# A change to a kernel

A Trainium2 kernel in Tile for eight cores. Each change is traced through the code before it is run; then its result is given, and at the end why.

## The kernel

This version passes the check below.

~~~python
import math
from concourse import bass, mybir
from concourse.libnrt import (
    PhysicalAddress,
    get_dma_mask_from_physical,
    logical_to_physical_core_id,
)
BF = mybir.dt.bfloat16
F32 = mybir.dt.float32
ALU = mybir.AluOpType
ACT = mybir.ActivationFunctionType
AX = mybir.AxisListType
def input_shard_spec():
    return {}
def kernel(tc, ins, outs):
    nc = tc.nc
    out = outs[0]
    x = ins["x"].rearrange("b c h w -> c b (h w)")
    with (
        tc.tile_pool(name="const", bufs=1) as cp,
        tc.tile_pool(name="work", bufs=1) as wp,
        tc.tile_pool(name="psc", bufs=4, space=bass.MemoryType.PSUM) as pc,
        tc.tile_pool(name="psm", bufs=3, space=bass.MemoryType.PSUM) as pm,
        tc.tile_pool(name="psy", bufs=1, space=bass.MemoryType.PSUM) as py,
    ):
        def cbank(dt=F32):
            return pc.tile([128, 512 if dt == F32 else 1024], dt, tag="c", name="c")
        def mbank():
            return pm.tile([128, 512], F32, tag="m", name="m")
        def wt(shape, dt, name):
            return wp.tile(shape, dt, name=name)
        def load(eng, name, shape, src, dt=BF):
            t = cp.tile(shape, dt, name=name)
            eng.dma_start(out=t[:], in_=src)
            return t
        pid = nc.vector.partition_id()
        nc.scalar.preload_act_table_set("natural_log_exp_and_others")
        xh = [cp.tile([128, 4, 256], BF, name=f"xh{i}") for i in range(2)]
        wq = load(nc.sync, "wq", [64, 128], ins["L0_conv_wq"][:, :])
        wk = load(nc.scalar, "wk", [64, 128], ins["L0_conv_wk"][:, :])
        nc.gpsimd.dma_start(out=xh[0][:], in_=x[:, 0:4, :])
        nc.sync.dma_start(out=xh[1][:], in_=x[:, 4:8, :])
        bq = load(nc.scalar, "bq", [64, 1], ins["L0_conv_bq"].rearrange("(p o) -> p o", o=1))
        wkm = load(nc.scalar, "wkm", [128, 1], ins["L0_conv_wkm"].rearrange("o c -> c o"))
        wv = load(nc.sync, "wv", [128, 128], ins["L0_conv_wv"][:, :])
        gam = load(nc.sync, "gam", [128, 1], ins["L0_conv_gamma"][:].partition_broadcast(128))
        ident = cp.tile([128, 128], BF, name="ident")
        nc.vector.memset(ident[:], 1.0)
        nc.gpsimd.affine_select(out=ident[:], in_=ident[:], compare_op=ALU.is_equal, fill=0.0,
                                base=0, pattern=[[-1, 128]], channel_multiplier=1)
        aw, ab = {}, {}
        for n in ("q", "k", "v", "out"):
            aw[n] = load(nc.sync, f"{n}_w", [128, 128], ins[f"L1_attn_{n}_w"][:, :])
        for n in ("q", "k", "v"):
            ab[n] = load(nc.gpsimd, f"{n}_b", [128, 1], ins[f"L1_attn_{n}_b"].rearrange("(p o) -> p o", o=1))
        ob = load(nc.gpsimd, "out_b", [1, 128], ins["L1_attn_out_b"].rearrange("(o p) -> o p", o=1))
        rw = load(nc.gpsimd, "rw", [128, 8], ins["L1_ffn_router_w"][:, :])
        w1 = load(nc.sync, "w1", [128, 8, 256], ins["L1_ffn_w1"].rearrange("e d f -> d e f"))
        w3 = load(nc.sync, "w3", [128, 8, 256], ins["L1_ffn_w3"].rearrange("e d f -> d e f"))
        w2 = load(nc.sync, "w2", [128, 8, 2, 128], ins["L1_ffn_w2"].rearrange("e (p j) d -> p e j d", j=2))
        every = [cp.tile([128, 8, 128], BF, name=f"every{i}") for i in range(2)]
        for i in range(2):
            nc.vector.memset(every[i][:], 0.0)
        with tc.collective(replica_groups=[list(range(8))], shared_outs=[every[0][:], every[1][:]], sems=2) as cc:
            blk = cp.tile([128, 128], BF, name="blk")
            nc.vector.memset(blk[:], 1.0)
            b3 = blk[:].rearrange("p (h d) -> p h d", d=16)
            nc.gpsimd.affine_select(out=b3, in_=b3, compare_op=ALU.is_ge, fill=0.0, base=0,
                                    pattern=[[-16, 8], [0, 16]], channel_multiplier=1)
            nc.gpsimd.affine_select(out=b3, in_=b3, compare_op=ALU.is_ge, fill=0.0, base=15,
                                    pattern=[[16, 8], [0, 16]], channel_multiplier=-1)
            wd = cp.tile([128, 8, 128], BF, name="wd")
            for d in range(8):
                nc.gpsimd.tensor_scalar(wd[:, d, :], blk[:], math.cos(math.pi / 16 * d), 1.0, ALU.mult, ALU.mult)
            identh = cp.tile([128, 128], BF, name="identh")
            nc.gpsimd.tensor_scalar(identh[:], ident[:], 0.5, 1.0, ALU.mult, ALU.mult)
            identf = cp.tile([128, 128], F32, name="identf")
            nc.gpsimd.tensor_copy(identf[:], ident[:])
            ones = cp.tile([1, 128], BF, name="ones")
            nc.vector.memset(ones[:], 1.0)
            eps5 = cp.tile([128, 1], F32, name="eps5")
            nc.vector.memset(eps5[:], 1e-5)
            mhalf = cp.tile([128, 1], F32, name="mhalf")
            nc.vector.memset(mhalf[:], -0.5)
            kpad = cp.tile([128, 352], BF, name="kpad")
            vpad = cp.tile([128, 352], BF, name="vpad")
            nc.vector.memset(kpad[:, 0:96], 0.0)
            nc.vector.memset(vpad[:, 0:96], 0.0)
            mt_ps = cbank()
            nc.tensor.matmul(mt_ps[:, 0:128], lhsT=wq[:], rhs=wk[:], start=True, stop=True)
            nc.tensor.matmul(mt_ps[:, 128:129], lhsT=wk[:], rhs=bq[:], start=True, stop=True)
            mt = cp.tile([128, 128], BF, name="mt")
            nc.vector.tensor_scalar_mul(mt[:], mt_ps[:, 0:128], 0.125)
            u = cp.tile([128, 1], F32, name="u")
            nc.vector.scalar_tensor_tensor(u[:], mt_ps[:, 128:129], 0.125, wkm[:], ALU.mult, ALU.add)
            gamf = cp.tile([128, 1], F32, name="gamf")
            nc.vector.tensor_copy(gamf[:], gam[:])
            wvT = cp.tile([128, 128], BF, name="wvT")
            awT = cp.tile([128, 4, 128], BF, name="awT")
            abf = cp.tile([128, 3], F32, name="abf")
            rwf = cp.tile([128, 8], F32, name="rwf")
            def prep_wv():
                ps = cbank(BF)
                nc.tensor.transpose(ps[:, 0:128], wv[:], ident[:])
                nc.vector.tensor_scalar_mul(wvT[:], ps[:, 0:128], gamf[:])
            def prep_attn():
                ps = cbank(BF)
                for i, n in enumerate(("q", "k", "v", "out")):
                    nc.tensor.transpose(ps[:, i * 128:(i + 1) * 128], aw[n][:], ident[:])
                nc.scalar.copy(awT[:].rearrange("p a b -> p (a b)"), ps[:, 0:512])
                for i, n in enumerate(("q", "k", "v")):
                    nc.gpsimd.tensor_copy(abf[:, i:i + 1], ab[n][:])
                nc.gpsimd.tensor_copy(rwf[:], rw[:])
            def rstd_act(var, tag):
                ln = wt([128, 1], F32, f"ln{tag}")
                r = wt([128, 1], F32, f"rstd{tag}")
                nc.scalar.activation(ln[:], var, ACT.Ln, bias=eps5[:])
                nc.scalar.activation(r[:], ln[:], ACT.Exp, scale=-0.5)
                return r
            def rstd_pool(var, tag):
                ve = wt([128, 1], F32, f"ve{tag}")
                r = wt([128, 1], F32, f"rstd{tag}")
                nc.vector.tensor_scalar_add(ve[:], var, 1e-5)
                nc.gpsimd.tensor_tensor(r[:], ve[:], mhalf[:], ALU.pow)
                return r
            def stats(src, tag):
                st = wt([128, 6], F32, f"st{tag}")
                mv = wt([128, 2], F32, f"mv{tag}")
                nc.vector.bn_stats(st[:], src)
                nc.vector.bn_aggr(mv[:], st[:])
                return mv
            X1, X2, X2T, CMB = {}, {}, {}, {}
            def l0(h):
                xs = xh[h]
                xo = wt([128, 4, 32], BF, f"xo{h}")
                nc.vector.tensor_copy(xo[:], xs[:, :, bass.ds(pid * 32, 32)])
                xof = xo[:].rearrange("p b m -> p (b m)")
                g_ps = cbank()
                nc.tensor.matmul(g_ps[:, 0:128], lhsT=mt[:], rhs=xof, start=True, stop=True)
                g = wt([128, 128], BF, f"g{h}")
                nc.vector.tensor_scalar_add(g[:], g_ps[:, 0:128], u[:])
                sim = cbank()
                for j in range(4):
                    nc.tensor.matmul(sim[32 * j:32 * j + 32, 0:256], lhsT=g[:, j * 32:(j + 1) * 32], rhs=xs[:, j, :],
                                     start=True, stop=True)
                nmax = wt([128, 1], F32, f"nmax{h}")
                nc.vector.tensor_reduce(nmax[:], sim[:, 0:256], axis=AX.X, op=ALU.max, negate=True)
                P = wt([128, 256], BF, f"P{h}")
                ssum = wt([128, 1], F32, f"ssum{h}")
                nc.scalar.activation(P[:], sim[:, 0:256], ACT.Exp, bias=nmax[:], accum_out=ssum[:])
                rs = wt([128, 1], F32, f"rs{h}")
                nc.vector.reciprocal(rs[:], ssum[:])
                if h == 0:
                    prep_wv()
                vT = wt([128, 4, 2, 128], BF, f"vT{h}")
                for p in range(2):
                    v_ps = cbank()
                    for i in range(4):
                        j, hh = divmod(p * 4 + i, 2)
                        nc.tensor.matmul(v_ps[:, i * 128:(i + 1) * 128], lhsT=xs[:, j, hh * 128:(hh + 1) * 128],
                                         rhs=wvT[:], start=True, stop=True)
                    dst = vT[:, 2 * p:2 * p + 2, :, :].rearrange("p a h o -> p (a h o)")
                    if p:
                        nc.vector.tensor_copy(dst, v_ps[:])
                    else:
                        nc.scalar.copy(dst, v_ps[:])
                xT_ps = cbank(BF)
                nc.tensor.transpose(xT_ps[:, 0:128], xof, ident[:])
                xT = wt([128, 128], BF, f"xT{h}")
                nc.scalar.copy(xT[:], xT_ps[:, 0:128])
                pt_ps = cbank(BF)
                for i in range(2):
                    nc.tensor.transpose(pt_ps[:, i * 128:(i + 1) * 128], P[:, i * 128:(i + 1) * 128], ident[:])
                PT = wt([128, 2, 128], BF, f"PT{h}")
                nc.vector.tensor_copy(PT[:].rearrange("p a b -> p (a b)"), pt_ps[:, 0:256])
                av = cbank()
                for j in range(4):
                    for i in range(2):
                        nc.tensor.matmul(av[32 * j:32 * j + 32, 0:128], lhsT=PT[:, i, 32 * j:32 * j + 32],
                                         rhs=vT[:, j, i, :], start=(i == 0), stop=(i == 1))
                x1 = wt([128, 128], F32, f"x1{h}")
                nc.vector.scalar_tensor_tensor(x1[:], av[:, 0:128], rs[:], xT[:], ALU.mult, ALU.add)
                X1[h] = x1
            def attn(h):
                x1 = X1[h]
                mv = stats(x1[:], f"a{h}")
                r = rstd_act(mv[:, 1:2], f"a{h}")
                xn = wt([128, 128], BF, f"xn{h}")
                nc.vector.tensor_scalar(xn[:], x1[:], mv[:, 0:1], r[:], ALU.subtract, ALU.mult)
                t_ps = cbank(BF)
                nc.tensor.transpose(t_ps[:, 0:128], xn[:], ident[:])
                lT = wt([128, 128], BF, f"lT{h}")
                nc.vector.tensor_copy(lT[:], t_ps[:, 0:128])
                if h == 0:
                    prep_attn()
                o = 96 + 128 * h
                q = wt([128, 128], BF, f"q{h}")
                ps = cbank()
                for i in range(3):
                    nc.tensor.matmul(ps[:, i * 128:(i + 1) * 128], lhsT=awT[:, i, :], rhs=lT[:], start=True, stop=True)
                nc.vector.tensor_scalar(q[:], ps[:, 0:128], abf[:, 0:1], 0.0, ALU.add, ALU.max)
                nc.scalar.activation(kpad[:, o:o + 128], ps[:, 128:256], ACT.Relu, bias=abf[:, 1:2])
                nc.scalar.activation(vpad[:, o:o + 128], ps[:, 256:384], ACT.Identity, bias=abf[:, 2:3])
                nd = 4 if h == 0 else 8
                def win(t, r0, n):
                    a = t[:, 32 * r0:32 * r0 + 128]
                    return bass.AP(a.tensor, a.offset, [a.ap[0], [32, n], [1, 128]])
                prod = wt([128, nd, 128], BF, f"prod{h}")
                T = wt([128, nd, 128], BF, f"T{h}")
                qb = q[:].unsqueeze(1).to_broadcast([128, 4, 128])
                for r0 in range(0, nd, 4):
                    nc.vector.tensor_tensor(prod[:, r0:r0 + 4, :], qb, win(kpad, r0, 4), ALU.mult)
                small = cbank()
                for r in range(nd):
                    d = nd - 1 - r
                    nc.tensor.matmul(small[:, 0:8], lhsT=prod[:, r, :], rhs=wd[:, d, ::16], start=(r == 0), stop=(r == nd - 1))
                rd = wt([128, 8], F32, f"rd{h}")
                nc.vector.tensor_scalar_max(rd[:], small[:, 0:8], 1e-6)
                nc.vector.reciprocal(rd[:], rd[:])
                rx = wt([128, 128], F32, f"rx{h}")
                nc.gpsimd.tensor_copy(rx[:].rearrange("p (a b) -> p a b", b=16),
                                      rd[:].unsqueeze(2).to_broadcast([128, 8, 16]))
                rb_ps = cbank()
                nc.tensor.matmul(rb_ps[:, 0:128], lhsT=rx[:], rhs=identf[:],
                                 start=True, stop=True)
                rb = wt([128, 128], F32, f"rb{h}")
                nc.scalar.copy(rb[:], rb_ps[:, 0:128])
                for r0 in range(0, nd, 4):
                    s_ps = cbank()
                    for i in range(4):
                        nc.tensor.matmul(s_ps[:, i * 128:(i + 1) * 128], lhsT=wd[:, nd - 1 - r0 - i, :], rhs=prod[:, r0 + i, :],
                                         start=True, stop=True)
                    nc.vector.tensor_tensor(T[:, r0:r0 + 4, :], s_ps[:].rearrange("p (a b) -> p a b", b=128), win(vpad, r0, 4),
                                            ALU.mult)
                num = cbank()
                for r in range(nd):
                    nc.tensor.matmul(num[:, 0:128], lhsT=ident[:], rhs=T[:, r, :], start=(r == 0), stop=(r == nd - 1))
                att = wt([128, 128], BF, f"att{h}")
                nc.vector.tensor_tensor(att[:], num[:, 0:128], rb[:], ALU.mult)
                ao = cbank()
                nc.tensor.matmul(ao[:, 0:128], lhsT=ones[:], rhs=ob[:], start=True, stop=False)
                nc.tensor.matmul(ao[:, 0:128], lhsT=att[:], rhs=awT[:, 3, :], start=False, stop=True)
                x2 = wt([128, 128], F32, f"x2{h}")
                nc.vector.tensor_tensor(x2[:], ao[:, 0:128], x1[:], ALU.add)
                X2[h] = x2
            def router(h):
                x2 = X2[h]
                mv = stats(x2[:], f"b{h}")
                r = rstd_act(mv[:, 1:2], f"b{h}") if h == 0 else rstd_pool(mv[:, 1:2], f"b{h}")
                xn = wt([128, 128], F32, f"yn{h}")
                nc.vector.tensor_scalar(xn[:], x2[:], mv[:, 0:1], r[:], ALU.subtract, ALU.mult)
                t_ps = cbank()
                nc.tensor.transpose(t_ps[:, 0:128], xn[:], identf[:])
                x2T = wt([128, 128], BF, f"x2T{h}")
                nc.vector.tensor_copy(x2T[:], t_ps[:, 0:128])
                x2Tf = wt([128, 128], F32, f"x2Tf{h}")
                nc.vector.tensor_copy(x2Tf[:], t_ps[:, 0:128])
                X2T[h] = x2T
                lg = cbank()
                nc.tensor.matmul(lg[:, 0:8], lhsT=x2Tf[:], rhs=rwf[:], start=True, stop=True)
                m8 = wt([128, 8], F32, f"m8{h}")
                nc.vector.max(m8[:], lg[:, 0:8])
                nb = wt([128, 1], F32, f"nb{h}")
                nc.vector.tensor_scalar(nb[:], m8[:, 0:1], m8[:, 1:2], -0.5, ALU.add, ALU.mult)
                th = wt([128, 8], F32, f"th{h}")
                nc.scalar.activation(th[:], lg[:, 0:8], ACT.Tanh, bias=nb[:])
                mk = wt([128, 8], F32, f"mk{h}")
                nc.vector.tensor_scalar(mk[:], lg[:, 0:8], m8[:, 1:2], None, ALU.is_ge)
                cmb = wt([128, 8], BF, f"cmb{h}")
                nc.vector.scalar_tensor_tensor(cmb[:], th[:], 1.0, mk[:], ALU.add, ALU.mult)
                CMB[h] = cmb
            Y, XS, MINE = {}, {}, {}
            def combine(h, half):
                if half == 0:
                    XS[h] = wt([128, 8, 128], BF, f"xs{h}")
                cb = mbank()
                for i in range(4):
                    e = half * 4 + i
                    nc.tensor.matmul(cb[:, i * 128:(i + 1) * 128], lhsT=CMB[h][:, e:e + 1].to_broadcast([128, 128]),
                                     rhs=identh[:], start=True, stop=True)
                x2b = X2T[h][:].unsqueeze(1).to_broadcast([128, 4, 128])
                dst = XS[h][:, half * 4:half * 4 + 4, :]
                if half == 0:
                    nc.vector.tensor_tensor(dst, cb[:].rearrange("p (a b) -> p a b", b=128), x2b, ALU.mult)
                else:
                    cs = wt([128, 4, 128], BF, f"cs{h}")
                    nc.scalar.copy(cs[:].rearrange("p a b -> p (a b)"), cb[:])
                    nc.gpsimd.tensor_tensor(dst, cs[:], x2b, ALU.mult)
            def moe_pair(h, p):
                if p == 0:
                    Y[h] = py.tile([128, 512], F32, tag="y", name="y")
                y = Y[h]
                gp = mbank()
                for i in range(2):
                    for j in range(2):
                        nc.tensor.matmul(gp[:, (2 * i + j) * 128:(2 * i + j + 1) * 128], lhsT=w1[:, 2 * p + i, j::2],
                                         rhs=X2T[h][:], start=True, stop=True)
                sg = wt([128, 512], BF, f"sg{h}{p}")
                nc.scalar.activation(sg[:], gp[:], ACT.Silu)
                if p in (0, 1):
                    combine(h, p)
                up = mbank()
                for i in range(2):
                    for j in range(2):
                        nc.tensor.matmul(up[:, (2 * i + j) * 128:(2 * i + j + 1) * 128], lhsT=w3[:, 2 * p + i, j::2],
                                         rhs=XS[h][:, 2 * p + i, :], start=True, stop=True)
                hb = wt([128, 512], BF, f"hb{h}{p}")
                nc.vector.tensor_tensor(hb[:], up[:], sg[:], ALU.mult)
                if p == 0:
                    nc.tensor.matmul(y[:, 0:128], lhsT=X2[h][:], rhs=identf[:], start=True, stop=False)
                for i in range(2):
                    for j in range(2):
                        nc.tensor.matmul(y[:, 0:128], lhsT=w2[:, 2 * p + i, j, :],
                                         rhs=hb[:, (2 * i + j) * 128:(2 * i + j + 1) * 128],
                                         start=False, stop=(p == 3 and i == 1 and j == 1))
            def finish(h):
                MINE[h] = wt([128, 128], BF, f"mine{h}")
                nc.vector.tensor_copy(MINE[h][:], Y[h][:, 0:128])
            def gather(h):
                recv = cc.sems[h]
                for arm in tc.SwitchCoreId([mybir.EngineType.Pool]):
                    rank = arm.logical % 8
                    base = arm.logical - rank
                    def phys(r):
                        return logical_to_physical_core_id(base + r, arm.node_id_4)
                    if rank == 0:
                        cc.wait_entry_barrier(synchronizes=[every[h][:]])
                        n = sum(bin(get_dma_mask_from_physical(phys(r), phys(0))).count("1") for r in range(1, 8))
                        cc.wait_inc(recv, n, acquire=[every[h][:]])
                    else:
                        pa = PhysicalAddress.from_phys(phys(0), node_id=arm.node_id_4)
                        cc.remote_dma(every[h][:, rank, :], MINE[h][:], remote_sem=recv, pid=pa.pnc, routing_id=pa.rid,
                                      dma_engine_mask=get_dma_mask_from_physical(arm.pa.phys, pa.phys))
            od = out.rearrange("b c h w -> c b (h w)")
            def store(h, engs):
                fin = wt([128, 4, 256], BF, f"fin{h}")
                f4 = fin[:].rearrange("p b (r m) -> p b r m", r=8)
                nc.gpsimd.tensor_copy(f4[:, :, 0, :], MINE[h][:].rearrange("p (b m) -> p b m", b=4))
                ev = every[h][:].rearrange("p r (b m) -> p b r m", b=4)
                n = len(engs)
                for i, (ce, de) in enumerate(engs):
                    sl = slice(i * 4 // n, (i + 1) * 4 // n)
                    for b in range(sl.start, sl.stop):
                        cpf = ce.copy if ce is nc.scalar else ce.tensor_copy
                        cpf(f4[:, b, 1:8, :], ev[:, b, 1:8, :])
                    de.dma_start(out=od[:, 4 * h + sl.start:4 * h + sl.stop, :], in_=fin[:, sl, :])
            l0(0)
            attn(0)
            router(0)
            nc.scalar.preload_act_table_set("silu_and_others")
            l0(1)
            attn(1)
            router(1)
            for p in range(4):
                moe_pair(0, p)
            finish(0)
            moe_pair(1, 0)
            moe_pair(1, 1)
            gather(0)
            store(0, [(nc.gpsimd, nc.sync)])
            moe_pair(1, 2)
            moe_pair(1, 3)
            finish(1)
            gather(1)
            store(1, [(nc.vector, nc.sync), (nc.scalar, nc.scalar)])
~~~

## The check

Each version is built for the chip and then run in the instruction-level simulator with its race detector on. The run must end, and the outputs must be finite and agree with the reference within bounds. A version can fail by a data race, a semaphore race, a deadlock, NaN or inf, wrong values, a read of memory that it has not written, or a refusal by the build. The simulator fills memory that was never written with NaN and refuses most reads of bytes that still belong to an earlier tile. Tile gives a tile its slot at its first write; tiles of one tag take their slots in the order in which the code first writes them, while other ready work may be reordered; a deadlock over slots is found when the kernel is built.

## Change 1, to the kernel above

~~~diff
--- before.py
+++ after.py
@@ -19,14 +19,15 @@
     with (
         tc.tile_pool(name="const", bufs=1) as cp,
         tc.tile_pool(name="work", bufs=1) as wp,
-        tc.tile_pool(name="psc", bufs=4, space=bass.MemoryType.PSUM) as pc,
+        tc.tile_pool(name="psa", bufs=2, space=bass.MemoryType.PSUM) as pa_,
+        tc.tile_pool(name="psb", bufs=2, space=bass.MemoryType.PSUM) as pb_,
         tc.tile_pool(name="psm", bufs=3, space=bass.MemoryType.PSUM) as pm,
         tc.tile_pool(name="psy", bufs=1, space=bass.MemoryType.PSUM) as py,
     ):
-        def cbank(dt=F32):
-            return pc.tile([128, 512 if dt == F32 else 1024], dt, tag="c", name="c")
-        def mbank():
-            return pm.tile([128, 512], F32, tag="m", name="m")
+        def cbank(h, dt=F32):
+            return (pa_, pb_)[h].tile([128, 512 if dt == F32 else 1024], dt, tag=f"c{h}", name=f"c{h}")
+        def mbank(dt=F32):
+            return pm.tile([128, 512 if dt == F32 else 1024], dt, tag="m", name="m")
         def wt(shape, dt, name):
             return wp.tile(shape, dt, name=name)
         def load(eng, name, shape, src, dt=BF):
@@ -34,16 +35,16 @@
             eng.dma_start(out=t[:], in_=src)
             return t
         pid = nc.vector.partition_id()
-        nc.scalar.preload_act_table_set("natural_log_exp_and_others")
+        nc.scalar.preload_act_table_set("exp_and_others")
         xh = [cp.tile([128, 4, 256], BF, name=f"xh{i}") for i in range(2)]
-        wq = load(nc.sync, "wq", [64, 128], ins["L0_conv_wq"][:, :])
+        nc.sync.dma_start(out=xh[0][:], in_=x[:, 0:4, :])
         wk = load(nc.scalar, "wk", [64, 128], ins["L0_conv_wk"][:, :])
-        nc.gpsimd.dma_start(out=xh[0][:], in_=x[:, 0:4, :])
+        wq = load(nc.scalar, "wq", [64, 128], ins["L0_conv_wq"][:, :])
+        bq = load(nc.gpsimd, "bq", [64, 1], ins["L0_conv_bq"].rearrange("(p o) -> p o", o=1))
+        wkm = load(nc.gpsimd, "wkm", [128, 1], ins["L0_conv_wkm"].rearrange("o c -> c o"))
+        gam = load(nc.gpsimd, "gam", [128, 1], ins["L0_conv_gamma"][:].partition_broadcast(128))
         nc.sync.dma_start(out=xh[1][:], in_=x[:, 4:8, :])
-        bq = load(nc.scalar, "bq", [64, 1], ins["L0_conv_bq"].rearrange("(p o) -> p o", o=1))
-        wkm = load(nc.scalar, "wkm", [128, 1], ins["L0_conv_wkm"].rearrange("o c -> c o"))
         wv = load(nc.sync, "wv", [128, 128], ins["L0_conv_wv"][:, :])
-        gam = load(nc.sync, "gam", [128, 1], ins["L0_conv_gamma"][:].partition_broadcast(128))
         ident = cp.tile([128, 128], BF, name="ident")
         nc.vector.memset(ident[:], 1.0)
         nc.gpsimd.affine_select(out=ident[:], in_=ident[:], compare_op=ALU.is_equal, fill=0.0,
@@ -54,13 +55,13 @@
         for n in ("q", "k", "v"):
             ab[n] = load(nc.gpsimd, f"{n}_b", [128, 1], ins[f"L1_attn_{n}_b"].rearrange("(p o) -> p o", o=1))
         ob = load(nc.gpsimd, "out_b", [1, 128], ins["L1_attn_out_b"].rearrange("(o p) -> o p", o=1))
-        rw = load(nc.gpsimd, "rw", [128, 8], ins["L1_ffn_router_w"][:, :])
+        rw = load(nc.sync, "rw", [128, 8], ins["L1_ffn_router_w"][:, :])
         w1 = load(nc.sync, "w1", [128, 8, 256], ins["L1_ffn_w1"].rearrange("e d f -> d e f"))
         w3 = load(nc.sync, "w3", [128, 8, 256], ins["L1_ffn_w3"].rearrange("e d f -> d e f"))
         w2 = load(nc.sync, "w2", [128, 8, 2, 128], ins["L1_ffn_w2"].rearrange("e (p j) d -> p e j d", j=2))
         every = [cp.tile([128, 8, 128], BF, name=f"every{i}") for i in range(2)]
         for i in range(2):
-            nc.vector.memset(every[i][:], 0.0)
+            nc.gpsimd.memset(every[i][:], 0.0)
         with tc.collective(replica_groups=[list(range(8))], shared_outs=[every[0][:], every[1][:]], sems=2) as cc:
             blk = cp.tile([128, 128], BF, name="blk")
             nc.vector.memset(blk[:], 1.0)
@@ -78,15 +79,13 @@
             nc.gpsimd.tensor_copy(identf[:], ident[:])
             ones = cp.tile([1, 128], BF, name="ones")
             nc.vector.memset(ones[:], 1.0)
-            eps5 = cp.tile([128, 1], F32, name="eps5")
-            nc.vector.memset(eps5[:], 1e-5)
             mhalf = cp.tile([128, 1], F32, name="mhalf")
             nc.vector.memset(mhalf[:], -0.5)
             kpad = cp.tile([128, 352], BF, name="kpad")
             vpad = cp.tile([128, 352], BF, name="vpad")
             nc.vector.memset(kpad[:, 0:96], 0.0)
             nc.vector.memset(vpad[:, 0:96], 0.0)
-            mt_ps = cbank()
+            mt_ps = mbank()
             nc.tensor.matmul(mt_ps[:, 0:128], lhsT=wq[:], rhs=wk[:], start=True, stop=True)
             nc.tensor.matmul(mt_ps[:, 128:129], lhsT=wk[:], rhs=bq[:], start=True, stop=True)
             mt = cp.tile([128, 128], BF, name="mt")
@@ -100,26 +99,20 @@
             abf = cp.tile([128, 3], F32, name="abf")
             rwf = cp.tile([128, 8], F32, name="rwf")
             def prep_wv():
-                ps = cbank(BF)
+                ps = mbank(BF)
                 nc.tensor.transpose(ps[:, 0:128], wv[:], ident[:])
                 nc.vector.tensor_scalar_mul(wvT[:], ps[:, 0:128], gamf[:])
             def prep_attn():
-                ps = cbank(BF)
+                ps = mbank(BF)
                 for i, n in enumerate(("q", "k", "v", "out")):
                     nc.tensor.transpose(ps[:, i * 128:(i + 1) * 128], aw[n][:], ident[:])
                 nc.scalar.copy(awT[:].rearrange("p a b -> p (a b)"), ps[:, 0:512])
                 for i, n in enumerate(("q", "k", "v")):
                     nc.gpsimd.tensor_copy(abf[:, i:i + 1], ab[n][:])
                 nc.gpsimd.tensor_copy(rwf[:], rw[:])
-            def rstd_act(var, tag):
-                ln = wt([128, 1], F32, f"ln{tag}")
+            def rstd(var, tag):
                 r = wt([128, 1], F32, f"rstd{tag}")
-                nc.scalar.activation(ln[:], var, ACT.Ln, bias=eps5[:])
-                nc.scalar.activation(r[:], ln[:], ACT.Exp, scale=-0.5)
-                return r
-            def rstd_pool(var, tag):
                 ve = wt([128, 1], F32, f"ve{tag}")
-                r = wt([128, 1], F32, f"rstd{tag}")
                 nc.vector.tensor_scalar_add(ve[:], var, 1e-5)
                 nc.gpsimd.tensor_tensor(r[:], ve[:], mhalf[:], ALU.pow)
                 return r
@@ -135,11 +128,11 @@
                 xo = wt([128, 4, 32], BF, f"xo{h}")
                 nc.vector.tensor_copy(xo[:], xs[:, :, bass.ds(pid * 32, 32)])
                 xof = xo[:].rearrange("p b m -> p (b m)")
-                g_ps = cbank()
+                g_ps = cbank(h)
                 nc.tensor.matmul(g_ps[:, 0:128], lhsT=mt[:], rhs=xof, start=True, stop=True)
                 g = wt([128, 128], BF, f"g{h}")
                 nc.vector.tensor_scalar_add(g[:], g_ps[:, 0:128], u[:])
-                sim = cbank()
+                sim = cbank(h)
                 for j in range(4):
                     nc.tensor.matmul(sim[32 * j:32 * j + 32, 0:256], lhsT=g[:, j * 32:(j + 1) * 32], rhs=xs[:, j, :],
                                      start=True, stop=True)
@@ -148,13 +141,16 @@
                 P = wt([128, 256], BF, f"P{h}")
                 ssum = wt([128, 1], F32, f"ssum{h}")
                 nc.scalar.activation(P[:], sim[:, 0:256], ACT.Exp, bias=nmax[:], accum_out=ssum[:])
+                if h == 1:
+                    dummy = wt([128, 1], F32, "dummy")
+                    nc.scalar.activation(dummy[:], ssum[:], ACT.Silu)
                 rs = wt([128, 1], F32, f"rs{h}")
                 nc.vector.reciprocal(rs[:], ssum[:])
                 if h == 0:
                     prep_wv()
                 vT = wt([128, 4, 2, 128], BF, f"vT{h}")
                 for p in range(2):
-                    v_ps = cbank()
+                    v_ps = mbank()
                     for i in range(4):
                         j, hh = divmod(p * 4 + i, 2)
                         nc.tensor.matmul(v_ps[:, i * 128:(i + 1) * 128], lhsT=xs[:, j, hh * 128:(hh + 1) * 128],
@@ -164,16 +160,16 @@
                         nc.vector.tensor_copy(dst, v_ps[:])
                     else:
                         nc.scalar.copy(dst, v_ps[:])
-                xT_ps = cbank(BF)
+                xT_ps = mbank(BF)
                 nc.tensor.transpose(xT_ps[:, 0:128], xof, ident[:])
                 xT = wt([128, 128], BF, f"xT{h}")
                 nc.scalar.copy(xT[:], xT_ps[:, 0:128])
-                pt_ps = cbank(BF)
+                pt_ps = cbank(h, BF)
                 for i in range(2):
                     nc.tensor.transpose(pt_ps[:, i * 128:(i + 1) * 128], P[:, i * 128:(i + 1) * 128], ident[:])
                 PT = wt([128, 2, 128], BF, f"PT{h}")
                 nc.vector.tensor_copy(PT[:].rearrange("p a b -> p (a b)"), pt_ps[:, 0:256])
-                av = cbank()
+                av = cbank(h)
                 for j in range(4):
                     for i in range(2):
                         nc.tensor.matmul(av[32 * j:32 * j + 32, 0:128], lhsT=PT[:, i, 32 * j:32 * j + 32],
@@ -184,10 +180,10 @@
             def attn(h):
                 x1 = X1[h]
                 mv = stats(x1[:], f"a{h}")
-                r = rstd_act(mv[:, 1:2], f"a{h}")
+                r = rstd(mv[:, 1:2], f"a{h}")
                 xn = wt([128, 128], BF, f"xn{h}")
                 nc.vector.tensor_scalar(xn[:], x1[:], mv[:, 0:1], r[:], ALU.subtract, ALU.mult)
-                t_ps = cbank(BF)
+                t_ps = cbank(h, BF)
                 nc.tensor.transpose(t_ps[:, 0:128], xn[:], ident[:])
                 lT = wt([128, 128], BF, f"lT{h}")
                 nc.vector.tensor_copy(lT[:], t_ps[:, 0:128])
@@ -195,7 +191,7 @@
                     prep_attn()
                 o = 96 + 128 * h
                 q = wt([128, 128], BF, f"q{h}")
-                ps = cbank()
+                ps = cbank(h)
                 for i in range(3):
                     nc.tensor.matmul(ps[:, i * 128:(i + 1) * 128], lhsT=awT[:, i, :], rhs=lT[:], start=True, stop=True)
                 nc.vector.tensor_scalar(q[:], ps[:, 0:128], abf[:, 0:1], 0.0, ALU.add, ALU.max)
@@ -210,7 +206,7 @@
                 qb = q[:].unsqueeze(1).to_broadcast([128, 4, 128])
                 for r0 in range(0, nd, 4):
                     nc.vector.tensor_tensor(prod[:, r0:r0 + 4, :], qb, win(kpad, r0, 4), ALU.mult)
-                small = cbank()
+                small = cbank(h)
                 for r in range(nd):
                     d = nd - 1 - r
                     nc.tensor.matmul(small[:, 0:8], lhsT=prod[:, r, :], rhs=wd[:, d, ::16], start=(r == 0), stop=(r == nd - 1))
@@ -220,24 +216,24 @@
                 rx = wt([128, 128], F32, f"rx{h}")
                 nc.gpsimd.tensor_copy(rx[:].rearrange("p (a b) -> p a b", b=16),
                                       rd[:].unsqueeze(2).to_broadcast([128, 8, 16]))
-                rb_ps = cbank()
+                rb_ps = cbank(h)
                 nc.tensor.matmul(rb_ps[:, 0:128], lhsT=rx[:], rhs=identf[:],
                                  start=True, stop=True)
                 rb = wt([128, 128], F32, f"rb{h}")
                 nc.scalar.copy(rb[:], rb_ps[:, 0:128])
                 for r0 in range(0, nd, 4):
-                    s_ps = cbank()
+                    s_ps = cbank(h)
                     for i in range(4):
                         nc.tensor.matmul(s_ps[:, i * 128:(i + 1) * 128], lhsT=wd[:, nd - 1 - r0 - i, :], rhs=prod[:, r0 + i, :],
                                          start=True, stop=True)
                     nc.vector.tensor_tensor(T[:, r0:r0 + 4, :], s_ps[:].rearrange("p (a b) -> p a b", b=128), win(vpad, r0, 4),
                                             ALU.mult)
-                num = cbank()
+                num = cbank(h)
                 for r in range(nd):
                     nc.tensor.matmul(num[:, 0:128], lhsT=ident[:], rhs=T[:, r, :], start=(r == 0), stop=(r == nd - 1))
                 att = wt([128, 128], BF, f"att{h}")
                 nc.vector.tensor_tensor(att[:], num[:, 0:128], rb[:], ALU.mult)
-                ao = cbank()
+                ao = cbank(h)
                 nc.tensor.matmul(ao[:, 0:128], lhsT=ones[:], rhs=ob[:], start=True, stop=False)
                 nc.tensor.matmul(ao[:, 0:128], lhsT=att[:], rhs=awT[:, 3, :], start=False, stop=True)
                 x2 = wt([128, 128], F32, f"x2{h}")
@@ -246,17 +242,17 @@
             def router(h):
                 x2 = X2[h]
                 mv = stats(x2[:], f"b{h}")
-                r = rstd_act(mv[:, 1:2], f"b{h}") if h == 0 else rstd_pool(mv[:, 1:2], f"b{h}")
+                r = rstd(mv[:, 1:2], f"b{h}")
                 xn = wt([128, 128], F32, f"yn{h}")
                 nc.vector.tensor_scalar(xn[:], x2[:], mv[:, 0:1], r[:], ALU.subtract, ALU.mult)
-                t_ps = cbank()
+                t_ps = cbank(h)
                 nc.tensor.transpose(t_ps[:, 0:128], xn[:], identf[:])
                 x2T = wt([128, 128], BF, f"x2T{h}")
                 nc.vector.tensor_copy(x2T[:], t_ps[:, 0:128])
                 x2Tf = wt([128, 128], F32, f"x2Tf{h}")
                 nc.vector.tensor_copy(x2Tf[:], t_ps[:, 0:128])
                 X2T[h] = x2T
-                lg = cbank()
+                lg = cbank(h)
                 nc.tensor.matmul(lg[:, 0:8], lhsT=x2Tf[:], rhs=rwf[:], start=True, stop=True)
                 m8 = wt([128, 8], F32, f"m8{h}")
                 nc.vector.max(m8[:], lg[:, 0:8])
@@ -345,10 +341,9 @@
                         cpf(f4[:, b, 1:8, :], ev[:, b, 1:8, :])
                     de.dma_start(out=od[:, 4 * h + sl.start:4 * h + sl.stop, :], in_=fin[:, sl, :])
             l0(0)
+            l0(1)
             attn(0)
             router(0)
-            nc.scalar.preload_act_table_set("silu_and_others")
-            l0(1)
             attn(1)
             router(1)
             for p in range(4):
~~~

### Trace

1. Hunks in order.
- Pools: `psc` (4 banks) becomes `psa` (2) and `psb` (2), tags `c0` and `c1`. `mbank` takes a dtype.
- Loads: first table set is now `exp_and_others`. `xh[0]` goes from gpsimd to sync, `wq` from sync to scalar, `bq`, `wkm` and `gam` go to gpsimd, `rw` goes from gpsimd to sync.
- `every` memsets go from vector to gpsimd.
- `eps5` is gone. `mt_ps`, `prep_wv`, `prep_attn`, both `v_ps` and `xT_ps` go to tag `m`.
- `rstd_act` and `rstd_pool` merge into `rstd`, with pow on gpsimd.
- A `dummy` Silu appears in `l0(1)`.
- Remaining `cbank()` calls get `h`.
- Calls: `l0(1)` moves before `attn(0)`; the silu preload is gone.

2. Bank count. `psa` 2 + `psb` 2 + `psm` 3 + `psy` 1 = 8 tiles of one bank each. F32 is 512 x 4 = 2048 bytes, BF is 1024 x 2 = 2048 bytes. The Trainium skill's PSUM page gives 8 banks of 2 KiB per partition, so this fits exactly, as 4+3+1 did.

3. Are there leftover names? The tail of the kernel outside the hunks uses `mbank()` in `combine` and `moe_pair`, which still works with its default dtype. Every `cbank` site (`g_ps`, `sim`, `pt_ps`, `av`, `t_ps`, `ps`, `small`, `rb_ps`, `s_ps`, `num`, `ao`, the router's `t_ps`, `lg`) carries `h`. `eps5` was read only in `rstd_act`, which is deleted along with its callers. `pa_` does not collide with `pa` in `gather`. No undefined name is left.

4. Can tag `c0`, with two slots, deadlock? Order in `l0(0)`: `g_ps` slot 0, `sim` slot 1, `pt_ps` slot 0 after `g` is read out, `av` slot 1 after `nmax` and `P` read `sim`. None needs a later tile of the tag to free it. `attn(0)`: `t_ps` waits for `g`-slot release through `PT`; `ps` waits for `x1`, which reads `av` and is already an ancestor of `t_ps`.

5. `ps` frees after `q`, `kpad` and `vpad` writes; all need only `abf`, filled by `prep_attn`. `small` takes the `t_ps` slot (read by `lT`). `rb_ps` takes the `ps` slot. `s_ps` takes the `small` slot, free after `rd`. `num` takes the `rb_ps` slot, free after `rb`. `ao` takes the `s_ps` slot, free after `T`. Does `ao` opening early with `ones` and `ob` block anything? Its second matmul needs `att`, which reads `num`, already holding a slot. Router: `t_ps` after `att`, `lg` after `x2`. Each release hangs on earlier tiles only.

6. For `h == 1`, `nd = 8`, so two `s_ps` trips: first in the `small` slot, second in the `rb_ps` slot, then `num` in the first `s_ps` slot, freed when `T[:, 0:4]` is written. `num` accumulates `T` 0..7, the second half of which comes from the second `s_ps`, already written. `ao` follows once that is read. The chain advances.

7. Tag `m`, three slots. Order: `mt_ps` s0, `prep_wv` s1, `v_ps` p=0 s2, p=1 s0, `xT_ps` s1, then `l0(1)`: `v_ps` s2, s0, `xT_ps` s1, then `prep_attn` s2, then the experts. `mt_ps` is freed by `mt` and `u`; `wvT` frees `prep_wv`; `vT` copies free `v_ps`; `xT` frees `xT_ps`. Is any of these readers dependent on a later `m` tile? `u` needs `wkm`, a DMA; `wvT` needs `gamf`, a copy of `gam`. None does. In the experts, `gp` is freed by `sg`, `cb` by `XS` or `cs`, `up` by `hb`; at most `gp`, `cb`, `up` matter, and `up` needs `XS` from `cb`, written earlier.

8. Accumulation across the shared tags. In `mt_ps` two `start=True` matmuls land in one bank on disjoint columns; the second clears bits, not data, and neither group is continued. In `av` groups run one after another, each on quadrant 32*j, complete before the next. `ao` and `num` own a whole bank. Nothing changes the grouping, and no bank is shared by two live tiles.

9. Reordering `l0(1)` before `attn(0)`. `l0(1)` reads `xh[1]`, `mt`, `u`, `wvT`, `ident`; `wvT` is written by `prep_wv` in `l0(0)`, still earlier. `attn(1)` reads `awT` and `abf` from `prep_attn` in `attn(0)`, and `kpad`, `vpad` columns 96:224 from `attn(0)`. `attn(0)` still precedes `attn(1)`. Its windows reach 7*32+128 = 352, with 224:352 written by itself and 0:96 by memset. `rwf` is written in `prep_attn` before `router(0)`. All writers come first.

10. DMA engine moves: does any need a cast? The DMA page ties casts to the GpSimd path. `wq`, `wk`, `bq`, `wkm`, `gam` and `xh[1]` already went through sync or scalar into BF tiles, so those sources are bf16, and `xh[0]` reads the same `x`. `rw` is different: it only ever went through gpsimd, so a float32 `L1_ffn_router_w` would now be refused on sync. The input declaration is not printed. `rw` is a BF tile later widened to `rwf`, and every other weight printed on sync loads as bf16, which points to bf16; this stays a small open risk.

11. `rstd`: `ve = var + 1e-5` on vector, then gpsimd pow with `mhalf = -0.5`. Operands are SBUF F32 [128,1], the very form `router(1)` already ran; bn variance is nonnegative, so the base is at least about 1e-5 and no NaN arises. Names `vea0`, `veb0`, `vea1`, `veb1`, and the matching `rstd` ones, are distinct. `mhalf` is memset before the first call.

12. Dummy Silu: input `ssum1`, written by the accumulating Exp just before it; the row maximum contributes 1, so it is finite and between 1 and 256. The output is unread. Could a missing table set give wrong values? The ScalarE page says a load is put before every activation that needs one; the old code already depended on this, running Exp and Ln after the silu preload. Relu, Identity, Tanh and Exp therefore stay right in any order.

13. `every` memsets on gpsimd target SBUF and precede the collective that names them in `shared_outs`. Could a peer's write land before the zeroing? The entry barrier's internals are not printed, but the memsets remain tracked writes to the declared tiles ahead of the collective. The receive count and `cc.sems[h]` are untouched. Reads of `every` in `store` come after `wait_inc` with `acquire` on rank 0.

14. Pool order: `gather(0)` on rank 0 waits for seven senders, which need nothing from rank 0 besides the entry barrier; the added pow operations sit before it and gate no peer. No cycle appears.

15. Weighing: slots, names, writers, tables and numerics all close. The riskiest new access is `rw` on `nc.sync`, closed only by its BF tile and the pattern of the other sync loads; next is two slots per half, closed by each tile's reader depending on earlier tiles only. The forecast is a pass, with a build refusal as the remaining doubt.

Verdict before the run: it passes the check (chance of passing: 84 in 100).

### Result

The version passed the check.

## Why change 1 passed

A near version read memory that it had not written, or went out of bounds:

~~~text
concourse.bass_interp.WorkerFailure: Worker process crashed during simulation: 3 (exit code 1), 7 (exit code 1)
Worker 3 raised RuntimeError: Attempt to read data for sbuf tensor every0_158 (id: 27) accessed memory that's uninitialized
(The other workers' errors are in this exception's `raised`, and on stderr.)
~~~

From that version to this one:

~~~diff
--- before.py
+++ after.py
@@ -61,4 +61,6 @@
         w2 = load(nc.sync, "w2", [128, 8, 2, 128], ins["L1_ffn_w2"].rearrange("e (p j) d -> p e j d", j=2))
         every = [cp.tile([128, 8, 128], BF, name=f"every{i}") for i in range(2)]
+        for i in range(2):
+            nc.gpsimd.memset(every[i][:], 0.0)
         with tc.collective(replica_groups=[list(range(8))], shared_outs=[every[0][:], every[1][:]], sems=2) as cc:
             blk = cp.tile([128, 128], BF, name="blk")
~~~

The weakest place is `every`, whose fill this change moves from `nc.vector.memset` to `nc.gpsimd.memset`. `store(h, …)` runs on every core and reads `ev[:, b, 1:8, :]`. Yet only rank 0 receives data there: in `gather` each other rank sends its `MINE[h]` to `phys(0)`, and `wait_inc(..., acquire=[every[h][:]])` stands only in the rank 0 arm. On ranks 1 to 7 no printed line writes slots 1 to 7 except `nc.gpsimd.memset(every[i][:], 0.0)`.

The near version lacks exactly those two lines. Its workers 3 and 7 crashed, and worker 3's message names an uninitialized read of `every0_158`. Worker 3 is a nonzero rank; the instruction is not named, but the only printed lines that read `every[0]` are the copies in `store(0, …)`. With the memset those cores read zeros.

The deciding rule, that a read of never-written bytes fails, comes from the check and the message. On rank 0 the seven senders fill slots 1 to 7, and the acquire orders `store`'s reads after the count. The rest holds too: 2 + 2 + 3 + 1 = 8 banks, as the PSUM skill page allows, and each slot is freed by readers that depend on earlier tiles. What unwritten bytes would give on a chip is not run.

The trace in hindsight. The forecast was right, but the deciding read was not examined: step 13 asked only whether a peer's write could precede the zeroing and covered the reads "on rank 0", leaving out that ranks 1 to 7 also run `store` and have no writer but the memset. Steps 4 to 7 closed the slot order; their counts hold on recounting. Step 3 is wrong in a detail that decides nothing: the callers of `rstd_act`, `attn` and `router`, are not deleted but now call `rstd`.

Step 14 is false in "`gather(0)` on rank 0 waits for seven senders": `wait_inc` without `block_collective=True` executes nothing and holds no engine; later accesses of `every[0]` wait for the count.

The result settles step 10's doubt: the build accepted `rw` on `nc.sync`. That step rested on an input dtype not printed, and step 13 left the barrier's internals open. Step 15's ranking of `rw` as riskiest missed `every`.

To carry over. When a buffer's fill is moved or dropped in a gather to one core, list which cores read the buffer and who writes those bytes on each of them, non-receiving cores included.
